# Rescheduled software pipeline in the second half: new stage orders for ramp and steady state, deferred tail of the last stage, later block loads, swapped order of the two time-mix products

A Trainium2 kernel in Tile, reviewed for correctness before it was run.

## The reference

~~~python
import numpy as np
import jax
import jax.numpy as jnp
def _softmax(x, axis=-1):
    return jax.nn.softmax(x, axis=axis)
def _gelu(x):
    return jax.nn.gelu(x, approximate=True)
def _silu(x):
    return jax.nn.silu(x)
def _sigmoid(x):
    return jax.nn.sigmoid(x)
def _layernorm(x, axis=-1, eps=1e-05):
    m = jnp.mean(x, axis=axis, keepdims=True)
    v = jnp.var(x, axis=axis, keepdims=True)
    return (x - m) / jnp.sqrt(v + eps)
def _scatter_add(tgt, idx, src, axis=0):
    return tgt.at[idx].add(src)
def _segment_sum(src, seg, n):
    return jax.ops.segment_sum(src, seg, n)
kernel_name = 'mk_sandwich_d2_jaxref_r4_745088'
def setup_inputs(seed: int=0):
    np.random.seed(seed)
    _w = jnp.asarray
    def _L0_attn_setup():
        import jax, jax.numpy as jnp
        import numpy as np
        EMBED_DIM = 256
        NUM_HEADS = 16
        HEAD_DIM = EMBED_DIM // NUM_HEADS
        key = jax.random.key(seed)
        k1, k2, k3 = jax.random.split(key, 3)
        inputs = jax.random.normal(k1, (4, 512, EMBED_DIM), dtype=jnp.float32)
        rotation_params = jax.random.normal(k2, (NUM_HEADS, HEAD_DIM), dtype=jnp.float32)
        entangle_params = jax.random.normal(k3, (NUM_HEADS, HEAD_DIM), dtype=jnp.float32)
        return {'inputs': inputs, 'rotation_params': rotation_params, 'entangle_params': entangle_params}
    _L0_attn_in = _L0_attn_setup()
    def _L0_ffn_setup():
        import jax, jax.numpy as jnp
        import numpy as np
        DIM = 256
        def _reference_tuple_inner(x, W_r, W_k, W_v, mu_r, mu_k):
            B, T, C = x.shape
            x_prev = jnp.concatenate([jnp.zeros((B, 1, C), x.dtype), x[:, :-1, :]], axis=1)
            xr = mu_r * x + (1.0 - mu_r) * x_prev
            xk = mu_k * x + (1.0 - mu_k) * x_prev
            r = jax.nn.sigmoid(jnp.einsum('btc,dc->btd', xr, W_r))
            k = jnp.einsum('btc,dc->btd', xk, W_k)
            k_act = jnp.square(jax.nn.relu(k))
            out = r * jnp.einsum('btc,dc->btd', k_act, W_v)
            new_state = x[:, -1, :]
            return (out, new_state)
        key = jax.random.key(seed)
        ks = jax.random.split(key, 6)
        B, T, C = (8, 512, DIM)
        x = jax.random.normal(ks[0], (B, T, C), dtype=jnp.float32)
        s = 1.0 / np.sqrt(C)
        W_r = jax.random.uniform(ks[1], (C, C), jnp.float32, -s, s)
        W_k = jax.random.uniform(ks[2], (C, C), jnp.float32, -s, s)
        W_v = jax.random.uniform(ks[3], (C, C), jnp.float32, -s, s)
        mu_r = jax.random.uniform(ks[4], (C,), jnp.float32)
        mu_k = jax.random.uniform(ks[5], (C,), jnp.float32)
        return {'x': x, 'W_r': W_r, 'W_k': W_k, 'W_v': W_v, 'mu_r': mu_r, 'mu_k': mu_k}
    _L0_ffn_in = _L0_ffn_setup()
    def _L1_attn_setup():
        import jax, jax.numpy as jnp
        import numpy as np
        D_MODEL = 256
        NHEAD = 8
        HEAD_DIM = D_MODEL // NHEAD
        D_FF = 1024
        EPS_ATTN = 1e-06
        EPS_LN = 1e-05
        def _layernorm(x, g, b):
            mu = jnp.mean(x, axis=-1, keepdims=True)
            var = jnp.var(x, axis=-1, keepdims=True)
            return (x - mu) * jax.lax.rsqrt(var + EPS_LN) * g + b
        def _linear_attention(q, k, v):
            Q = jax.nn.elu(q) + 1.0
            K = jax.nn.elu(k) + 1.0
            v_length = v.shape[1]
            v = v / v_length
            KV = jnp.einsum('nshd,nshv->nhdv', K, v)
            Z = 1.0 / (jnp.einsum('nlhd,nhd->nlh', Q, K.sum(axis=1)) + EPS_ATTN)
            out = jnp.einsum('nlhd,nhdv,nlh->nlhv', Q, KV, Z) * v_length
            return out
        key = jax.random.key(seed)
        ks = jax.random.split(key, 12)
        s = 1.0 / np.sqrt(D_MODEL)
        sf = 1.0 / np.sqrt(D_FF)
        return {'x': jax.random.normal(ks[0], (2, 1024, D_MODEL), jnp.float32), 'wq': jax.random.normal(ks[1], (D_MODEL, D_MODEL), jnp.float32) * s, 'wk': jax.random.normal(ks[2], (D_MODEL, D_MODEL), jnp.float32) * s, 'wv': jax.random.normal(ks[3], (D_MODEL, D_MODEL), jnp.float32) * s, 'w1': jax.random.normal(ks[4], (D_FF, D_MODEL), jnp.float32) * s, 'b1': jnp.zeros((D_FF,), jnp.float32), 'w2': jax.random.normal(ks[5], (D_MODEL, D_FF), jnp.float32) * sf, 'b2': jnp.zeros((D_MODEL,), jnp.float32), 'g1': jnp.ones((D_MODEL,), jnp.float32), 'be1': jnp.zeros((D_MODEL,), jnp.float32), 'g2': jnp.ones((D_MODEL,), jnp.float32), 'be2': jnp.zeros((D_MODEL,), jnp.float32)}
    _L1_attn_in = _L1_attn_setup()
    def _L1_ffn_setup():
        import jax, jax.numpy as jnp
        import numpy as np
        DIM = 256
        HIDDEN = 768
        SCALE = 1.0 / 127.0
        def _dequant(w_int, dtype):
            return w_int.astype(dtype) * jnp.asarray(SCALE, dtype)
        key = jax.random.key(seed)
        k_x, k_g, k_u, k_d = jax.random.split(key, 4)
        x = jax.random.normal(k_x, (4, 512, DIM), dtype=jnp.float32)
        w_gate = jax.random.randint(k_g, (HIDDEN, DIM), -127, 128, dtype=jnp.int32)
        w_up = jax.random.randint(k_u, (HIDDEN, DIM), -127, 128, dtype=jnp.int32)
        w_down = jax.random.randint(k_d, (DIM, HIDDEN), -127, 128, dtype=jnp.int32)
        return {'x': x, 'w_gate': w_gate, 'w_up': w_up, 'w_down': w_down}
    _L1_ffn_in = _L1_ffn_setup()
    _d = {'L0_attn_inputs': _L0_attn_in['inputs'], 'L0_attn_rotation_params': _L0_attn_in['rotation_params'], 'L0_attn_entangle_params': _L0_attn_in['entangle_params'], 'L0_ffn_W_r': _L0_ffn_in['W_r'], 'L0_ffn_W_k': _L0_ffn_in['W_k'], 'L0_ffn_W_v': _L0_ffn_in['W_v'], 'L0_ffn_mu_r': _L0_ffn_in['mu_r'], 'L0_ffn_mu_k': _L0_ffn_in['mu_k'], 'L1_attn_wq': _L1_attn_in['wq'], 'L1_attn_wk': _L1_attn_in['wk'], 'L1_attn_wv': _L1_attn_in['wv'], 'L1_attn_w1': _L1_attn_in['w1'], 'L1_attn_b1': _L1_attn_in['b1'], 'L1_attn_w2': _L1_attn_in['w2'], 'L1_attn_b2': _L1_attn_in['b2'], 'L1_attn_g1': _L1_attn_in['g1'], 'L1_attn_be1': _L1_attn_in['be1'], 'L1_attn_g2': _L1_attn_in['g2'], 'L1_attn_be2': _L1_attn_in['be2'], 'L1_ffn_w_gate': _L1_ffn_in['w_gate'], 'L1_ffn_w_up': _L1_ffn_in['w_up'], 'L1_ffn_w_down': _L1_ffn_in['w_down']}
    _x0 = _d['L0_attn_inputs']
    _d['L0_attn_inputs'] = jax.random.normal(jax.random.fold_in(jax.random.key(seed), 1), (4, 2048, 256), dtype=_x0.dtype)
    del _x0
    return _d
def reference(L0_attn_inputs, L0_attn_rotation_params, L0_attn_entangle_params, L0_ffn_W_r, L0_ffn_W_k, L0_ffn_W_v, L0_ffn_mu_r, L0_ffn_mu_k, L1_attn_wq, L1_attn_wk, L1_attn_wv, L1_attn_w1, L1_attn_b1, L1_attn_w2, L1_attn_b2, L1_attn_g1, L1_attn_be1, L1_attn_g2, L1_attn_be2, L1_ffn_w_gate, L1_ffn_w_up, L1_ffn_w_down):
    def _L0_attn_ref(inputs, rotation_params, entangle_params):
        import jax, jax.numpy as jnp
        import numpy as np
        EMBED_DIM = 256
        NUM_HEADS = 16
        HEAD_DIM = EMBED_DIM // NUM_HEADS
        B, T, _ = inputs.shape
        x = inputs.reshape(B, T, NUM_HEADS, HEAD_DIM).transpose(0, 2, 1, 3)
        q = x * rotation_params[None, :, None, :]
        k = x * entangle_params[None, :, None, :]
        v = x
        scale = 1.0 / np.sqrt(HEAD_DIM).astype(np.float32)
        attn_scores = jnp.einsum('bhid,bhjd->bhij', q, k) * scale
        attn_weights = jax.nn.softmax(attn_scores, axis=-1)
        out = jnp.einsum('bhij,bhjd->bhid', attn_weights, v)
        out = out.transpose(0, 2, 1, 3).reshape(B, T, EMBED_DIM)
        return out
    def _L0_ffn_ref(x, W_r, W_k, W_v, mu_r, mu_k):
        import jax, jax.numpy as jnp
        import numpy as np
        DIM = 256
        def _reference_tuple_inner(x, W_r, W_k, W_v, mu_r, mu_k):
            B, T, C = x.shape
            x_prev = jnp.concatenate([jnp.zeros((B, 1, C), x.dtype), x[:, :-1, :]], axis=1)
            xr = mu_r * x + (1.0 - mu_r) * x_prev
            xk = mu_k * x + (1.0 - mu_k) * x_prev
            r = jax.nn.sigmoid(jnp.einsum('btc,dc->btd', xr, W_r))
            k = jnp.einsum('btc,dc->btd', xk, W_k)
            k_act = jnp.square(jax.nn.relu(k))
            out = r * jnp.einsum('btc,dc->btd', k_act, W_v)
            new_state = x[:, -1, :]
            return (out, new_state)
        return _reference_tuple_inner(x, W_r, W_k, W_v, mu_r, mu_k)[0]
    def _L1_attn_ref(x, wq, wk, wv, w1, b1, w2, b2, g1, be1, g2, be2):
        import jax, jax.numpy as jnp
        import numpy as np
        D_MODEL = 256
        NHEAD = 8
        HEAD_DIM = D_MODEL // NHEAD
        D_FF = 1024
        EPS_ATTN = 1e-06
        EPS_LN = 1e-05
        def _layernorm(x, g, b):
            mu = jnp.mean(x, axis=-1, keepdims=True)
            var = jnp.var(x, axis=-1, keepdims=True)
            return (x - mu) * jax.lax.rsqrt(var + EPS_LN) * g + b
        def _linear_attention(q, k, v):
            Q = jax.nn.elu(q) + 1.0
            K = jax.nn.elu(k) + 1.0
            v_length = v.shape[1]
            v = v / v_length
            KV = jnp.einsum('nshd,nshv->nhdv', K, v)
            Z = 1.0 / (jnp.einsum('nlhd,nhd->nlh', Q, K.sum(axis=1)) + EPS_ATTN)
            out = jnp.einsum('nlhd,nhdv,nlh->nlhv', Q, KV, Z) * v_length
            return out
        N, L, C = x.shape
        x2 = _layernorm(x, g1, be1)
        q = (x2 @ wq.T).reshape(N, L, NHEAD, HEAD_DIM)
        k = (x2 @ wk.T).reshape(N, L, NHEAD, HEAD_DIM)
        v = (x2 @ wv.T).reshape(N, L, NHEAD, HEAD_DIM)
        msg = _linear_attention(q, k, v).reshape(N, L, C)
        x = x + msg
        x2 = _layernorm(x, g2, be2)
        h = jax.nn.gelu(x2 @ w1.T + b1, approximate=False)
        x = x + (h @ w2.T + b2)
        return x
    def _L1_ffn_ref(x, w_gate, w_up, w_down):
        import jax, jax.numpy as jnp
        import numpy as np
        DIM = 256
        HIDDEN = 768
        SCALE = 1.0 / 127.0
        def _dequant(w_int, dtype):
            return w_int.astype(dtype) * jnp.asarray(SCALE, dtype)
        wg = _dequant(w_gate, x.dtype)
        wu = _dequant(w_up, x.dtype)
        wd = _dequant(w_down, x.dtype)
        gate = jnp.einsum('bsd,hd->bsh', x, wg)
        up = jnp.einsum('bsd,hd->bsh', x, wu)
        h = jax.nn.silu(gate) * up
        return jnp.einsum('bsh,dh->bsd', h, wd)
    x = L0_attn_inputs
    x = x + _layernorm(_L0_attn_ref(_layernorm(x, axis=-1), L0_attn_rotation_params, L0_attn_entangle_params), axis=-1)
    x = x + _layernorm(_L0_ffn_ref(_layernorm(x, axis=-1), L0_ffn_W_r, L0_ffn_W_k, L0_ffn_W_v, L0_ffn_mu_r, L0_ffn_mu_k), axis=-1)
    x = x + _layernorm(_L1_attn_ref(_layernorm(x, axis=-1), L1_attn_wq, L1_attn_wk, L1_attn_wv, L1_attn_w1, L1_attn_b1, L1_attn_w2, L1_attn_b2, L1_attn_g1, L1_attn_be1, L1_attn_g2, L1_attn_be2), axis=-1)
    x = x + _layernorm(_L1_ffn_ref(_layernorm(x, axis=-1), L1_ffn_w_gate, L1_ffn_w_up, L1_ffn_w_down), axis=-1)
    return x
_drawn_inputs = setup_inputs
def setup_inputs(seed=0):
    import zlib
    import numpy as np
    out = dict(_drawn_inputs(seed))
    spreads = {'L1_attn_b1': (0.0, 0.34),
     'L1_attn_b2': (0.0, 0.1),
     'L1_attn_g1': (1.0, 0.6),
     'L1_attn_be1': (0.0, 0.1),
     'L1_attn_g2': (1.0, 0.2),
     'L1_attn_be2': (0.0, 0.348)}
    factors = {'L1_attn_wq': 8.0, 'L1_attn_wk': 8.0}
    for name, (base, spread) in spreads.items():
        noise = np.random.default_rng([zlib.crc32(name.encode()), seed]).standard_normal(out[name].shape)
        drawn = base * np.exp(spread * noise) if base else spread * noise
        out[name] = jnp.asarray(drawn.astype(out[name].dtype))
    for name, factor in factors.items():
        out[name] = (out[name] * factor).astype(out[name].dtype)
    return out
~~~

## The kernel before

This version passed the check below.

~~~python
from contextlib import ExitStack
import numpy as np
import concourse.bass as bass
import concourse.tile as tile
from concourse import mybir
from concourse._compat import with_exitstack
from concourse.masks import make_identity
FP = mybir.dt.float32
FR = mybir.dt.float32r
I32 = mybir.dt.int32
AF = mybir.ActivationFunctionType
ALU = mybir.AluOpType
AX = mybir.AxisListType
PSUM = bass.MemoryType.PSUM
P = 128
C = 256
CC = C // P
EPS_LN = 1e-5
EPS_ATTN = 1e-6
DEQUANT = float(np.float32(1.0 / 127.0))
HD = 16
GH = 4
HROWS = 64
VW = HD + 1
IB = 512
LEAD = 20
VLAG = 2
class InOrder:
    def __init__(self, tc, engine):
        self._tc, self._engine = tc, engine
    def __getattr__(self, name):
        method = getattr(self._engine, name)
        return lambda *args, **kw: self._tc.keep_in_program_order(method(*args, **kw))
@with_exitstack
def sandwich_kernel(ctx: ExitStack, tc: tile.TileContext, a: dict, out: bass.AP):
    nc = tc.nc
    B, T, _ = a["x"].shape
    NIT = T // P
    NBLK = T // IB
    NTILE = B * NIT
    NG = C // (HD * GH)
    FF = a["w1T"].shape[1]
    HID = a["wgT"].shape[1]
    NF = FF // P
    NHID = HID // P
    const = ctx.enter_context(tc.tile_pool(name="const", bufs=1))
    dram = ctx.enter_context(tc.tile_pool(name="dram", bufs=1, space=bass.MemoryType.DRAM))
    x_rows = a["x"].rearrange("b (t p) c -> p (b t) c", p=P)
    out_rows = out.rearrange("b (t p) c -> p (b t) c", p=P)
    mids = [
        [dram.tile([P, 4, C], FP, tag=f"mid{b}_{k}", name=f"mid{b}_{k}") for k in range(NBLK)]
        for b in range(B)
    ]
    ident = const.tile([P, P], FP, tag="ident", name="ident")
    make_identity(nc, ident)
    neghalf = const.tile([P, NIT], FP, tag="neghalf", name="neghalf")
    nc.gpsimd.memset(neghalf, -0.5)
    qk_scale = const.tile([P, NG], FP, tag="qk_scale", name="qk_scale")
    for i, src in enumerate((a["rot"], a["ent"])):
        nc.scalar.dma_start(
            out=qk_scale[64 * i : 64 * i + 64, :],
            in_=src.rearrange("(n h) d -> (h d) n", h=GH),
        )
    nc.vector.tensor_scalar(
        qk_scale[:64, :], qk_scale[:64, :], 1.0 / float(np.sqrt(HD)), None, ALU.mult
    )
    def vec(name, n):
        t = const.tile([P, n], FP, tag=name, name=name)
        nc.scalar.dma_start(out=t, in_=a[name].rearrange("(c p) -> p c", p=P))
        return t
    mu_r, mu_k = vec("mu_r", CC), vec("mu_k", CC)
    g1, be1, g2, be2 = (vec(n, CC) for n in ("g1", "be1", "g2", "be2"))
    b1 = vec("b1", NF)
    b2 = const.tile([P, C], FP, tag="b2", name="b2")
    nc.scalar.dma_start(out=b2, in_=a["b2"].partition_broadcast(P))
    om_r = const.tile([P, CC], FP, tag="om_r", name="om_r")
    om_k = const.tile([P, CC], FP, tag="om_k", name="om_k")
    for om, mu in ((om_r, mu_r), (om_k, mu_k)):
        nc.vector.tensor_scalar(om, mu, -1.0, 1.0, ALU.mult, ALU.add)
    def weight(pool, name, rows, cols):
        t = pool.tile([P, rows // P, cols], FP, tag=name, name=name)
        nc.scalar.dma_start(out=t, in_=a[name].rearrange("(c p) d -> p c d", p=P))
        return t
    WrT, WkT, WvT, wqT = (weight(const, n, C, C) for n in ("WrT", "WkT", "WvT", "wqT"))
    wkv = const.tile([P, CC, 2 * C], FP, tag="wkv", name="wkv")
    for i, n in enumerate(("wkT", "wvT")):
        nc.scalar.dma_start(
            out=wkv[:, :, i * C : (i + 1) * C], in_=a[n].rearrange("(c p) d -> p c d", p=P)
        )
    w1T = weight(const, "w1T", C, FF)
    w2T = weight(const, "w2T", FF, C)
    def ln_stats(pool, srcs, tag, dve=nc.vector):
        n = len(srcs)
        st = pool.tile([P, n, 6], FP, tag=f"{tag}_st", name=f"{tag}_st")
        mv = pool.tile([P, n, 2], FP, tag=f"{tag}_mv", name=f"{tag}_mv")
        ve = pool.tile([P, n], FP, tag=f"{tag}_ve", name=f"{tag}_ve")
        rs = pool.tile([P, n], FP, tag=f"{tag}_rs", name=f"{tag}_rs")
        for i, s in enumerate(srcs):
            dve.bn_stats(st[:, i, :], s)
            dve.bn_aggr(mv[:, i, :], st[:, i, :])
        dve.tensor_scalar(ve, mv[:, :, 1], EPS_LN, None, ALU.add)
        nc.gpsimd.tensor_tensor(rs, ve, neghalf[:, :n], ALU.pow)
        return mv, rs
    def ln_apply(dst, src, mv, rs, i, dve=nc.vector):
        dve.tensor_scalar(
            dst, src, mv[:, i, 0:1], rs[:, i : i + 1], ALU.subtract, ALU.mult
        )
    with ExitStack() as s:
        att = s.enter_context(tc.tile_pool(name="att", bufs=1))
        att2 = s.enter_context(tc.tile_pool(name="att2", bufs=2))
        ppool = s.enter_context(tc.tile_pool(name="probs", bufs=3))
        ps_1 = s.enter_context(tc.tile_pool(name="ps_1", bufs=3, space=PSUM))
        ps_2 = s.enter_context(tc.tile_pool(name="ps_2", bufs=2, space=PSUM))
        ps_a = s.enter_context(tc.tile_pool(name="ps_a", bufs=1, space=PSUM))
        pe, act, dve = (InOrder(tc, e) for e in (nc.tensor, nc.scalar, nc.vector))
        NGB = B * NG
        STEPS = NIT * NBLK
        xs, xps, qs, ks, xms, picks = {}, [], [], [], [], []
        for r in range(2):
            xp = att.tile([P, NIT, GH * VW + 32 - VW], FP, tag=f"xp{r}", name=f"xp{r}")
            nc.gpsimd.memset(xp, 1.0)
            xps.append(xp)
            qs.append([att.tile([P, T], FR, tag=f"q{r}{p}", name=f"q{r}{p}") for p in range(2)])
            ks.append([att.tile([P, T], FR, tag=f"k{r}{p}", name=f"k{r}{p}") for p in range(2)])
            xm = att.tile([P, 4, P], FR, tag=f"xm{r}", name=f"xm{r}")
            nc.gpsimd.memset(xm.bitcast(FP), 0.0)
            xms.append(xm)
        for p in range(2):
            pick = att.tile([P, P], FR, tag=f"pick{p}", name=f"pick{p}")
            nc.gpsimd.memset(pick.bitcast(FP), 0.0)
            for i in range(2):
                r0 = 64 * i + 32 * p
                nc.gpsimd.memset(pick.bitcast(FP)[r0 : r0 + 2, :], 1.0)
            picks.append(pick)
        stats, maxima, mrows, outs, accs, probs, scores = {}, {}, {}, {}, {}, {}, {}
        def heads(n):
            return xps[n % 2][:, :, : GH * VW].rearrange("p t (h d) -> p t h d", d=VW)
        def load(b):
            xs[b] = att2.tile([P, NIT, C], FP, tag="x", name="x")
            for k in range(NBLK):
                nc.sync.dma_start(
                    out=xs[b][:, 4 * k : 4 * k + 4, :],
                    in_=x_rows[:, b * NIT + 4 * k : b * NIT + 4 * k + 4, :],
                )
        def prep_stats(b, it):
            if it == 0:
                stats[b] = [
                    att2.tile([P, NIT] + more, FP, tag=f"lnx_{t}", name=f"lnx_{t}")
                    for t, more in (("nm", []), ("rs", []), ("mv", [2]), ("st", [6]))
                ]
            nm, rs, mv, st = stats[b]
            dve.bn_stats(st[:, it, :], xs[b][:, it, :])
            dve.bn_aggr(mv[:, it, :], st[:, it, :])
            if it % 4 == 3:
                t = slice(it - 3, it + 1)
                dve.tensor_scalar(nm[:, t], mv[:, t, 0], -1.0, None, ALU.mult)
                nc.gpsimd.tensor_scalar(rs[:, t], mv[:, t, 1], EPS_LN, None, ALU.add)
                nc.gpsimd.tensor_tensor(rs[:, t], rs[:, t], neghalf[:, :4], ALU.pow)
        def prep_x(n, blk):
            b, g = divmod(n, NG)
            nm, rs = stats[b][:2]
            for i in range(4 * blk, 4 * blk + 4):
                nc.gpsimd.tensor_scalar(
                    heads(n)[:, i, :, :HD],
                    xs[b][:, i, g * GH * HD : (g + 1) * GH * HD].rearrange(
                        "p (h d) -> p h d", d=HD
                    ),
                    nm[:, i : i + 1],
                    rs[:, i : i + 1],
                    ALU.add,
                    ALU.mult,
                )
        def prep_xd(n, blk):
            b, g = divmod(n, NG)
            nm, rs = stats[b][:2]
            xd = att.tile([P, 4, 2, GH * HD], FP, tag="xd", name="xd")
            for i in range(4):
                it = 4 * blk + i
                xh = xs[b][:, it, g * GH * HD : (g + 1) * GH * HD]
                nc.gpsimd.tensor_scalar(
                    xd[:, i],
                    xh.unsqueeze(1).broadcast_to([P, 2, GH * HD]),
                    nm[:, it : it + 1],
                    rs[:, it : it + 1],
                    ALU.add,
                    ALU.mult,
                )
            return xd
        def split(n, blk, tick):
            pending[tick] = n, blk, prep_xd(n, blk)
        def prep_qk(n, blk, xd, t):
            for i in range(4):
                pe.transpose(t[:, i, :], xd[:, i].rearrange("p a c -> p (a c)"), ident)
            return lambda: parts_qk(n, blk, t)
        def parts_qk(n, blk, t):
            t = t.rearrange("p i c -> p (i c)")
            scale = qk_scale[:, n % NG : n % NG + 1]
            hi = att2.tile([P, IB], FR, tag="hi", name="hi")
            lo = att2.tile([P, IB], FR, tag="lo", name="lo")
            xe = att.tile([P, IB], FP, tag="xe", name="xe")
            act.activation(hi, t, AF.Copy, scale=scale)
            act.activation(xe, t, AF.Copy, scale=scale)
            nc.gpsimd.tensor_tensor(lo, xe, hi.bitcast(FP), ALU.subtract)
            cols = slice(blk * IB, (blk + 1) * IB)
            for p in range(2):
                for r in range(4):
                    for dst, part, c0 in (
                        (qs[n % 2][p], (hi, lo, hi, lo)[r], 32 * p),
                        (ks[n % 2][p], (hi, hi, lo, lo)[r], 64 + 32 * p),
                    ):
                        nc.sync.dma_start(
                            out=dst.bitcast(FP)[r::4, cols], in_=part.bitcast(FP)[c0 : c0 + 32, :]
                        )
        def product(out, lhs, l0, rhs, r0, half, last):
            rows = slice(HROWS * half, HROWS * (half + 1))
            pe.matmul(
                out, lhsT=lhs[rows, l0 : l0 + P], rhs=rhs[rows, r0 : r0 + IB], start=True, stop=last
            )
        def pass1(st, h):
            n, i = divmod(st, STEPS)
            it, jq = divmod(i, NBLK)
            blk = it // 4
            if it % 4 == 0 and (n, blk) not in maxima:
                maxima[n, blk] = att2.tile([P, 4, GH, NBLK], FP, tag="mx", name="mx")
            t = ps_1.tile([P, IB], FP, tag="s", name="s")
            pair, half = divmod(h, 2)
            product(t, qs[n % 2][pair], it * P, ks[n % 2][pair], jq * IB, half, True)
            dve.tensor_reduce(maxima[n, blk][:, it % 4, h, jq : jq + 1], t, AX.X, ALU.max)
        def pass2(st, h, part):
            n, i = divmod(st, STEPS)
            iq, jt = divmod(i, NIT)
            pair, half = divmod(h, 2)
            if part == 0:
                if half == 0:
                    scores[pair] = ps_2.tile([P, 2, IB], FP, tag="w", name="w")
                product(
                    scores[pair][:, half, :],
                    ks[n % 2][pair],
                    jt * P,
                    qs[n % 2][pair],
                    iq * IB,
                    half,
                    False,
                )
                return
            rows = slice(HROWS * half, HROWS * (half + 1))
            pe.matmul(
                scores[pair][:, half, :],
                lhsT=picks[pair][rows, :],
                rhs=mrows[n, iq][rows, :],
                start=False,
                stop=True,
            )
            if half == 1:
                p = ppool.tile([P, 2, IB], FP, tag=f"p{pair}", name=f"p{pair}")
                act.activation(p, scores.pop(pair), AF.Exp)
                probs[st, pair] = p
        def max_parts(n, blk):
            xm = xms[blk % 2]
            nm = att2.tile([P, 4, 2, 2], FP, tag="nm", name="nm")
            dve.tensor_reduce(
                nm.rearrange("p t a s -> p t (a s)"),
                maxima.pop((n, blk)),
                AX.X,
                ALU.max,
                negate=True,
            )
            parts = xm.rearrange("p t (s a k) -> p t a s k", s=2, a=4)[:, :, :2]
            dve.tensor_copy(parts[..., 0], nm)
            dve.tensor_tensor(
                parts[..., 1], nm, parts.bitcast(FP)[..., 0], ALU.subtract
            )
        def max_rows(n, blk, t):
            xm = xms[blk % 2]
            for i in range(4):
                pe.transpose(t[:, i, :], xm.bitcast(FP)[:, i, :], ident)
            m = att2.tile([P, IB], FR, tag="mrow", name="mrow")
            mrows[n, blk] = m
            return lambda: act.copy(m, t.rearrange("p i c -> p (i c)"))
        def values(st):
            n, i = divmod(st, STEPS)
            iq, jt = divmod(i, NIT)
            if jt == 0:
                accs[n, iq] = ps_a.tile([P, IB], FP, tag="acc", name="acc")
            acc = accs[n, iq]
            for h in range(GH):
                pe.matmul(
                    acc[32 * h : 32 * h + 32, :],
                    lhsT=xps[n % 2][:, jt, h * VW : h * VW + 32],
                    rhs=probs[st, h // 2][:, h % 2, :],
                    start=(jt == 0),
                    stop=(jt == NIT - 1),
                )
            for pair in range(2):
                probs.pop((st, pair))
        def evacuate(n, iq):
            o = att2.tile([P, IB], FP, tag="oT", name="oT")
            act.copy(o, accs.pop((n, iq)))
            return o
        def finish(n, iq, o):
            b, g = divmod(n, NG)
            t = ps_1.tile([P, 4, GH, 32], FP, tag="s", name="ot")
            for i in range(4):
                pe.transpose(
                    t[:, i, :, :].rearrange("p h d -> p (h d)"), o[:, i * P : (i + 1) * P], ident
                )
            rec = att2.tile([P, 4, GH], FP, tag="rec", name="rec")
            dve.reciprocal(rec, t[:, :, :, HD])
            if g == 0 and iq == 0:
                outs[b] = att.tile([P, NIT, C], FP, tag="attn", name="attn")
            dst = outs[b][:, 4 * iq : 4 * iq + 4, g * GH * HD : (g + 1) * GH * HD]
            dve.tensor_tensor(
                dst.rearrange("p i (h d) -> p i h d", d=HD),
                t[:, :, :, :HD],
                rec.unsqueeze(3).broadcast_to([P, 4, GH, HD]),
                ALU.mult,
            )
            if g == NG - 1:
                attn = outs[b][:, 4 * iq : 4 * iq + 4, :]
                st, mv, rs = (
                    att2.tile([P, 4] + more, FP, tag=f"lno_{t}", name=f"lno_{t}")
                    for t, more in (("st", [6]), ("mv", [2]), ("rs", []))
                )
                def sums(i):
                    dve.bn_stats(st[:, i, :], attn[:, i, :])
                    dve.bn_aggr(mv[:, i, :], st[:, i, :])
                def end():
                    nc.gpsimd.tensor_scalar(rs, mv[:, :, 1], EPS_LN, None, ALU.add)
                    nc.gpsimd.tensor_tensor(rs, rs, neghalf[:, :4], ALU.pow)
                    for i in range(4):
                        ln_apply(attn[:, i, :], attn[:, i, :], mv, rs, i, nc.gpsimd)
                    xb = xs[b][:, 4 * iq : 4 * iq + 4, :]
                    nc.gpsimd.tensor_tensor(xb, xb, attn, ALU.add)
                    nc.sync.dma_start(out=mids[b][iq], in_=xb)
                for i in range(4):
                    at(now[0] + 1 + i, lambda i=i: sums(i))
                at(now[0] + 4, end)
        later, now, pending, rows, done = {}, [0], {}, [], []
        def at(tick, fn):
            later.setdefault(tick, []).append(fn)
        load(0)
        load(1)
        for blk in range(NBLK):
            for i in range(4):
                prep_stats(0, 4 * blk + i)
            t = ps_2.tile([P, 2, 4, P], FP, tag="w", name="t")
            prep_qk(0, blk, prep_xd(0, blk), t[:, 1])()
        for blk in range(NBLK):
            prep_x(0, blk)
        for n in range(1, NGB):
            t0 = (n - 1) * STEPS + LEAD + VLAG + 4
            if n % NG == 0:
                if n > NG:
                    at(t0 - 3 * STEPS, lambda b=n // NG: load(b))
                for it in range(NIT):
                    at(t0 - 20 + it, lambda b=n // NG, it=it: prep_stats(b, it))
            for blk in range(NBLK):
                t = (n - 1) * STEPS + 25 + 8 * blk
                at(t - 3, lambda n=n, blk=blk, t=t: split(n, blk, t))
                at(t + 1, lambda n=n, blk=blk: prep_x(n, blk))
        order = (
            ((1, 3), (2, 0), (3, 0), (2, 1), (3, 1), (1, 0))
            + ((1, 1), (2, 2), (3, 2), (2, 3), (1, 2), (3, 3))
        )
        for tick in range(NGB * STEPS + LEAD + VLAG):
            now[0] = tick
            st1, st2 = tick, tick - LEAD
            if st2 >= VLAG:
                st = st2 - VLAG
                values(st)
                if st % NIT == NIT - 1:
                    n, iq = st // STEPS, st % STEPS // NIT
                    done.append((n, iq, evacuate(n, iq)))
            for kind, h in order:
                if kind == 1 and st1 < NGB * STEPS:
                    pass1(st1, h)
                if kind > 1 and 0 <= st2 < NGB * STEPS:
                    pass2(st2, h, kind - 2)
            if st1 < NGB * STEPS and st1 % 16 == 15:
                n, blk = st1 // STEPS, st1 % STEPS // 16
                max_parts(n, blk)
                rows.append((n, blk))
            turned = []
            if (tick % 16 == 1 and rows) or tick in pending:
                t = ps_2.tile([P, 2, 4, P], FP, tag="w", name="t")
                if tick % 16 == 1 and rows:
                    turned.append(max_rows(*rows.pop(), t[:, 0]))
                if tick in pending:
                    turned.append(prep_qk(*pending.pop(tick), t[:, 1]))
            if tick % 16 == 1 and done:
                finish(*done.pop())
            for fn in turned:
                fn()
            for fn in later.pop(tick, []):
                fn()
        finish(*done.pop())
        while later:
            now[0] = min(later)
            for fn in later.pop(now[0]):
                fn()
    pe, act, dve = (InOrder(tc, e) for e in (nc.tensor, nc.scalar, nc.vector))
    wpool = ctx.enter_context(tc.tile_pool(name="wpool", bufs=1))
    wq = {
        n: wpool.tile([P, rows // P, cols], FP, tag=n, name=n)
        for n, rows, cols in (("wgT", C, HID), ("wuT", C, HID), ("wdT", HID, C))
    }
    NB = B * NBLK
    LAG_A, LAG_B, LAG_I = 2, 2 + NBLK, 3 + NBLK
    blocks = ctx.enter_context(tc.tile_pool(name="blocks", bufs=LAG_I + 2))
    quer = ctx.enter_context(tc.tile_pool(name="quer", bufs=LAG_B - LAG_A + 1))
    small = ctx.enter_context(tc.tile_pool(name="small", bufs=LAG_B - LAG_A + 2))
    one = ctx.enter_context(tc.tile_pool(name="one", bufs=1))
    two = ctx.enter_context(tc.tile_pool(name="two", bufs=2))
    three = ctx.enter_context(tc.tile_pool(name="three", bufs=3))
    ps_t = ctx.enter_context(tc.tile_pool(name="ps_t", bufs=2, space=PSUM))
    ps_m = ctx.enter_context(tc.tile_pool(name="ps_m", bufs=4, space=PSUM))
    ps_kv = ctx.enter_context(tc.tile_pool(name="ps_kv", bufs=1, space=PSUM))
    def convert(name):
        wi = one.tile(list(wq[name].shape), I32, tag="gT", name="wi")
        nc.sync.dma_start(out=wi, in_=a[name].rearrange("(c p) d -> p c d", p=P))
        dve.tensor_scalar(wq[name], wi, DEQUANT, None, ALU.mult)
    kvms, vs = [], []
    for r in range(2):
        kvm = one.tile([P, CC, P + 4], FP, tag=f"kvm{r}", name=f"kvm{r}")
        nc.gpsimd.memset(kvm, 0.0)
        kvms.append(kvm)
        v = one.tile([P, CC, P + 4], FP, tag=f"v{r}", name=f"v{r}")
        nc.gpsimd.memset(v, 1.0 / T)
        vs.append(v)
    def mm_tile():
        return ps_m.tile([P, IB], FP, tag="m", name="m")
    def linear(dst, lhs, rhs, n):
        for c in range(n):
            pe.matmul(dst, lhsT=lhs(c), rhs=rhs(c), start=(c == 0), stop=(c == n - 1))
    def sums(src, tag, pool=two):
        return ln_stats(pool, [src[:, i, :] for i in range(4)], tag, dve)
    def apply(dst, src, stats):
        for i in range(4):
            ln_apply(dst[:, i, :], src[:, i, :], *stats, i, dve)
    def norm(dst, src, stats):
        mv, rs = stats
        nb = two.tile([P, 4], FP, tag="nb", name="nb")
        nc.gpsimd.tensor_tensor(nb, mv[:, :, 0], rs, ALU.mult)
        nc.gpsimd.tensor_scalar(nb, nb, -1.0, None, ALU.mult)
        for i in range(4):
            act.activation(
                dst[:, i, :],
                src[:, i, :],
                AF.Identity,
                bias=nb[:, i : i + 1],
                scale=rs[:, i : i + 1],
            )
    def to_channels(src, evac):
        for c in range(CC):
            t = ps_t.tile([P, 4, P], FP, tag="t", name="t")
            for i in range(4):
                pe.transpose(t[:, i, :], src[:, i, c * P : (c + 1) * P], ident)
            evac(c, t.rearrange("p i k -> p (i k)"))
    def block_tile(tag):
        return (three if tag == "h" else two).tile([P, 4, C], FP, tag=tag, name=tag)
    def residual(x, o):
        for i in range(4):
            nc.gpsimd.tensor_tensor(x[:, i, :], x[:, i, :], o[:, i, :], ALU.add)
    def elu1(dst, src, n):
        e = three.tile([P, IB], FP, tag="tmp", name="elu")
        dve.tensor_scalar(e[:, :n], src, 0.0, None, ALU.min)
        act.activation(e[:, :n], e[:, :n], AF.Exp)
        dve.scalar_tensor_tensor(dst, src, 0.0, e[:, :n], ALU.max, ALU.add)
    xs, before, queries, kvacc, tails = {}, {}, {}, {}, {}
    def load(j):
        xs[j] = blocks.tile([P, 4, C], FP, tag="x", name="x")
        nc.sync.dma_start(out=xs[j], in_=mids[j // NBLK][j % NBLK])
    def stage_f(j):
        x = xs[j]
        st = sums(x, "lnf")
        yield "sums"
        h = block_tile("h")
        norm(h, x, st)
        yield "norm"
        hT = one.tile([P, CC, IB + 1], FP, tag="hT", name="hT")
        if j % NBLK == 0:
            dve.memset(hT[:, :, 0:1], 0.0)
        else:
            dve.tensor_copy(hT[:, :, 0:1], tails[j - 1])
        to_channels(h, lambda c, t: act.copy(hT[:, c, 1 : IB + 1], t))
        tails[j] = two.tile([P, CC, 1], FP, tag="tail", name="tail")
        dve.tensor_copy(tails[j], hT[:, :, IB : IB + 1])
        yield "turn"
        mixed = []
        for mu, om, nm in ((mu_r, om_r, "xr"), (mu_k, om_k, "xk")):
            m = one.tile([P, CC, IB], FP, tag=nm, name=nm)
            for c in range(CC):
                w = three.tile([P, IB], FP, tag="tmp", name="shift")
                act.activation(w, hT[:, c, 0:IB], AF.Copy, scale=om[:, c : c + 1])
                dve.scalar_tensor_tensor(
                    m[:, c, :], hT[:, c, 1 : IB + 1], mu[:, c : c + 1], w, ALU.mult, ALU.add
                )
            mixed.append(m)
        xr, xk = mixed
        yield "mix"
        ka = one.tile([P, CC, IB], FP, tag="ka", name="ka")
        for d in range(CC):
            kp = mm_tile()
            linear(kp, lambda c: WkT[:, c, d * P : (d + 1) * P], lambda c: xk[:, c, :], CC)
            act.activation(ka[:, d, :], kp, AF.Relu)
            nc.gpsimd.tensor_tensor(ka[:, d, :], ka[:, d, :], ka[:, d, :], ALU.mult)
            yield f"k{d}"
        r = one.tile([P, 4, C], FP, tag="r", name="r")
        for i in range(4):
            rp = mm_tile()
            linear(
                rp[:, :C], lambda c: xr[:, c, i * P : (i + 1) * P], lambda c: WrT[:, c, :], CC
            )
            act.activation(r[:, i, :], rp[:, :C], AF.Sigmoid)
        yield "r"
        o = block_tile("o")
        for i in range(4):
            vp = mm_tile()
            linear(
                vp[:, :C], lambda c: ka[:, c, i * P : (i + 1) * P], lambda c: WvT[:, c, :], CC
            )
            dve.tensor_tensor(o[:, i, :], vp[:, :C], r[:, i, :], ALU.mult)
        yield "v"
        st = sums(o, "lno")
        yield "osums"
        apply(o, o, st)
        residual(x, o)
        yield "x"
    def affine(dst, g, be):
        return lambda c, t: act.activation(
            dst[:, c, :], t, AF.Identity, bias=be[:, c : c + 1], scale=g[:, c : c + 1]
        )
    def stage_a(j):
        x, k = xs[j], j % NBLK
        before[j] = st = sums(x, "lna", small)
        yield "sums"
        h = block_tile("h")
        norm(h, x, st)
        st = sums(h, "lnz")
        yield "norm"
        norm(h, h, st)
        yield "norm2"
        zT = two.tile([P, CC, IB], FP, tag="zT", name="zT")
        to_channels(h, affine(zT, g1, be1))
        yield "turn"
        queries[j] = QT = quer.tile([P, CC, IB], FP, tag="QT", name="QT")
        for d in range(CC):
            qp = mm_tile()
            linear(qp, lambda c: wqT[:, c, d * P : (d + 1) * P], lambda c: zT[:, c, :], CC)
            elu1(QT[:, d, :], qp, IB)
            yield f"q{d}"
        if k == 0:
            kvacc[0] = [ps_kv.tile([P, P + 4], FP, tag=f"kv{c}", name=f"kv{c}") for c in range(CC)]
        kv = kvacc[0]
        def gather(i, K, V):
            for c in range(CC):
                pe.matmul(
                    kv[c],
                    lhsT=K[:, c * P : (c + 1) * P],
                    rhs=V[:, c, :],
                    start=(k == 0 and i == 0),
                    stop=(k == NBLK - 1 and i == 3),
                )
        last = None
        for i in range(4):
            kvp = mm_tile()
            linear(kvp, lambda c: zT[:, c, i * P : (i + 1) * P], lambda c: wkv[:, c, :], CC)
            K = two.tile([P, C], FP, tag="K", name="K")
            elu1(K, kvp[:, :C], C)
            V = vs[i % 2]
            act.activation(
                V[:, :, :P],
                kvp[:, C:].rearrange("p (c d) -> p c d", c=CC),
                AF.Copy,
                scale=1.0 / T,
            )
            if last:
                gather(*last)
            last = i, K, V
            yield f"kv{i}"
        gather(*last)
        if k == NBLK - 1:
            kvm = kvms[j // NBLK % 2]
            for c in range(CC):
                for g in range(4):
                    rows = slice(32 * g, 32 * g + 32)
                    dve.tensor_copy(kvm[rows, c, rows], kv[c][rows, rows])
                    dve.tensor_copy(
                        kvm[rows, c, P + g : P + g + 1], kv[c][rows, P + g : P + g + 1]
                    )
        yield "kv4"
    def stage_b(j):
        x, kvm, QT = xs[j], kvms[j // NBLK % 2], queries.pop(j)
        mv, rs = before.pop(j)
        hb = two.tile([P, 4, C], FP, tag="hb", name="hb")
        for i in range(4):
            ln_apply(hb[:, i, :], x[:, i, :], mv, rs, i, nc.gpsimd)
        yield "pre"
        for i in range(4):
            mp = mm_tile()
            m3 = mp[:, : CC * (P + 4)].rearrange("p (c k) -> p c k", c=CC)
            for c in range(CC):
                pe.matmul(
                    m3[:, c, :],
                    lhsT=QT[:, c, i * P : (i + 1) * P],
                    rhs=kvm[:, c, :],
                    start=True,
                    stop=True,
                )
            zr = two.tile([P, CC, 4], FP, tag="zr", name="zr")
            dve.tensor_scalar(zr, m3[:, :, P : P + 4], EPS_ATTN / T, None, ALU.add)
            dve.reciprocal(zr, zr)
            msg = three.tile([P, C], FP, tag="msg", name="msg")
            dve.tensor_tensor(
                msg.rearrange("p (c h v) -> p c h v", c=CC, h=4),
                m3[:, :, :P].rearrange("p c (h v) -> p c h v", h=4),
                zr.unsqueeze(3).broadcast_to([P, CC, 4, 32]),
                ALU.mult,
            )
            nc.gpsimd.tensor_tensor(hb[:, i, :], hb[:, i, :], msg, ALU.add)
        yield "msg"
        st = sums(hb, "lnb")
        yield "sums"
        z = block_tile("h")
        norm(z, hb, st)
        yield "norm"
        zT = two.tile([P, CC, IB], FP, tag="zT", name="zT")
        to_channels(z, affine(zT, g2, be2))
        yield "turn"
        hf = one.tile([P, NF, IB], FP, tag="hf", name="hf")
        for f in range(NF):
            fp = mm_tile()
            linear(fp, lambda c: w1T[:, c, f * P : (f + 1) * P], lambda c: zT[:, c, :], CC)
            act.activation(hf[:, f, :], fp, AF.Gelu, bias=b1[:, f : f + 1])
            if f % 2:
                yield f"up{f // 2}"
        o = block_tile("o")
        for i in range(4):
            yp = mm_tile()
            linear(yp[:, :C], lambda f: hf[:, f, i * P : (i + 1) * P], lambda f: w2T[:, f, :], NF)
            dve.tensor_tensor(o[:, i, :], yp[:, :C], b2, ALU.add)
            nc.gpsimd.tensor_tensor(o[:, i, :], o[:, i, :], hb[:, i, :], ALU.add)
            yield f"down{i}"
        st = sums(o, "lno")
        yield "osums"
        apply(o, o, st)
        residual(x, o)
        yield "x"
    def stage_i(j):
        x = xs.pop(j)
        st = sums(x, "lni")
        yield "sums"
        h = block_tile("h")
        norm(h, x, st)
        yield "norm"
        hT = two.tile([P, CC, IB], FP, tag="zT", name="hT")
        to_channels(h, lambda c, t: dve.tensor_copy(hT[:, c, :], t))
        yield "turn"
        gT = one.tile([P, NHID, IB], FP, tag="gT", name="gT")
        for f in range(NHID):
            gp, up = mm_tile(), mm_tile()
            for w, dst in ((wq["wgT"], gp), (wq["wuT"], up)):
                linear(dst, lambda c: w[:, c, f * P : (f + 1) * P], lambda c: hT[:, c, :], CC)
            gs = three.tile([P, IB], FP, tag="tmp", name="gs")
            act.activation(gs, gp, AF.Silu)
            dve.tensor_tensor(gT[:, f, :], gs, up, ALU.mult)
            yield f"gate{f}"
        o = block_tile("o")
        for i in range(4):
            yp = mm_tile()
            linear(
                yp[:, :C],
                lambda f: gT[:, f, i * P : (i + 1) * P],
                lambda f: wq["wdT"][:, f, :],
                NHID,
            )
            act.copy(o[:, i, :], yp[:, :C])
            yield f"down{i}"
        st = sums(o, "lno")
        yield "osums"
        apply(o, o, st)
        residual(x, o)
        nc.sync.dma_start(out=out_rows[:, 4 * j : 4 * j + 4, :], in_=x)
        yield "x"
    FULL = (
        "b:msg f:turn i:turn i:gate0 a:turn f:mix i:gate1 b:sums i:gate2 f:k0 b:norm i:gate3 f:k1 "
        "b:turn i:gate4 i:gate5 f:r b:up0 f:v b:up1 f:osums b:up2 f:x b:up3 a:q0 b:down0 a:q1 "
        "next:a.sums b:down1 b:down2 next:a.norm b:down3 a:kv0 next:b.pre i:down0 b:osums a:kv1 "
        "i:down1 b:x a:kv2 next:a.norm2 i:down2 next:i.sums a:kv3 next:f.sums i:down3 a:kv4 "
        "next:i.norm next:f.norm i:osums i:x"
    )
    RAMP = (
        "f:turn f:mix a:turn a:q0 a:q1 f:k0 f:k1 a:kv0 a:kv1 f:r a:kv2 f:v a:kv3 next:f.sums a:kv4 "
        "f:osums next:f.norm f:x next:a.sums next:a.norm next:a.norm2 next:b.pre"
    )
    MAKE = {"f": (stage_f, 0), "a": (stage_a, LAG_A), "b": (stage_b, LAG_B), "i": (stage_i, LAG_I)}
    live = {}
    def step(p, stage, part):
        make, lag = MAKE[stage]
        j = p - lag
        if not 0 <= j < NB:
            return
        if (stage, j) not in live:
            live[stage, j] = make(j)
        name = next(live[stage, j])
        assert name == part, (stage, j, name, part)
    for j in range(2):
        load(j)
    step(0, "f", "sums")
    step(0, "f", "norm")
    for p in range(NB + LAG_I):
        if p < 3:
            convert(("wgT", "wuT", "wdT")[p])
        for item in (RAMP if p < LAG_B else FULL).split():
            stage, part = item.split(":")
            if stage == "next":
                stage, part = part.split(".")
                step(p + 1, stage, part)
            else:
                step(p, stage, part)
        if p + 2 < NB:
            load(p + 2)
_PLAIN = {
    "x": "L0_attn_inputs",
    "rot": "L0_attn_rotation_params",
    "ent": "L0_attn_entangle_params",
    "mu_r": "L0_ffn_mu_r",
    "mu_k": "L0_ffn_mu_k",
    "b1": "L1_attn_b1",
    "b2": "L1_attn_b2",
    "g1": "L1_attn_g1",
    "be1": "L1_attn_be1",
    "g2": "L1_attn_g2",
    "be2": "L1_attn_be2",
}
_TRANSPOSED = {
    "WrT": "L0_ffn_W_r",
    "WkT": "L0_ffn_W_k",
    "WvT": "L0_ffn_W_v",
    "wqT": "L1_attn_wq",
    "wkT": "L1_attn_wk",
    "wvT": "L1_attn_wv",
    "w1T": "L1_attn_w1",
    "w2T": "L1_attn_w2",
    "wgT": "L1_ffn_w_gate",
    "wuT": "L1_ffn_w_up",
    "wdT": "L1_ffn_w_down",
}
def kernel(**inputs):
    import concourse.bacc as bacc
    from concourse.bass_utils import run_bass_kernel_spmd
    nc = bacc.Bacc("TRN2", target_bir_lowering=False, num_devices=1)
    arrays, aps = {}, {}
    def give(name, array):
        array = np.ascontiguousarray(array)
        arrays[f"in_{name}"] = array
        aps[name] = nc.dram_tensor(
            f"in_{name}", array.shape, mybir.dt.from_np(array.dtype), kind="ExternalInput"
        ).ap()
    for name, key in _PLAIN.items():
        give(name, np.asarray(inputs[key]))
    for name, key in _TRANSPOSED.items():
        give(name, np.asarray(inputs[key]).T)
    out = nc.dram_tensor("out", arrays["in_x"].shape, FP, kind="ExternalOutput").ap()
    with tile.TileContext(nc) as tc:
        sandwich_kernel(tc, aps, out)
    r = run_bass_kernel_spmd(nc, [arrays], core_ids=[0])
    return r.results[0]["out"]
~~~

## The change

The second half interleaves four stages (f, a, b, i) over 16 blocks by walking a string of stage parts. The change reorders those strings so that the tensor engine always has independent matmuls while the vector and scalar engines finish norms and activations. It moves the last stage's closing norm and store into the following period with a new `last:` prefix and, in `FULL`, places the block load right after the store that frees its buffer. It also makes `xk` before `xr`, because `k0` and `k1` need it first.

~~~diff
--- before.py
+++ after.py
@@ -486,18 +486,18 @@
         tails[j] = two.tile([P, CC, 1], FP, tag="tail", name="tail")
         dve.tensor_copy(tails[j], hT[:, :, IB : IB + 1])
         yield "turn"
         mixed = []
-        for mu, om, nm in ((mu_r, om_r, "xr"), (mu_k, om_k, "xk")):
+        for mu, om, nm in ((mu_k, om_k, "xk"), (mu_r, om_r, "xr")):
             m = one.tile([P, CC, IB], FP, tag=nm, name=nm)
             for c in range(CC):
                 w = three.tile([P, IB], FP, tag="tmp", name="shift")
                 act.activation(w, hT[:, c, 0:IB], AF.Copy, scale=om[:, c : c + 1])
                 dve.scalar_tensor_tensor(
                     m[:, c, :], hT[:, c, 1 : IB + 1], mu[:, c : c + 1], w, ALU.mult, ALU.add
                 )
             mixed.append(m)
-        xr, xk = mixed
+        xk, xr = mixed
         yield "mix"
         ka = one.tile([P, CC, IB], FP, tag="ka", name="ka")
         for d in range(CC):
             kp = mm_tile()
@@ -682,17 +682,17 @@
         residual(x, o)
         nc.sync.dma_start(out=out_rows[:, 4 * j : 4 * j + 4, :], in_=x)
         yield "x"
     FULL = (
-        "b:msg f:turn i:turn i:gate0 a:turn f:mix i:gate1 b:sums i:gate2 f:k0 b:norm i:gate3 f:k1 "
-        "b:turn i:gate4 i:gate5 f:r b:up0 f:v b:up1 f:osums b:up2 f:x b:up3 a:q0 b:down0 a:q1 "
-        "next:a.sums b:down1 b:down2 next:a.norm b:down3 a:kv0 next:b.pre i:down0 b:osums a:kv1 "
-        "i:down1 b:x a:kv2 next:a.norm2 i:down2 next:i.sums a:kv3 next:f.sums i:down3 a:kv4 "
-        "next:i.norm next:f.norm i:osums i:x"
+        "f:turn i:turn b:msg i:gate0 a:turn last:i.osums f:mix i:gate1 b:sums last:i.x load i:gate2 f:k0 "
+        "b:norm i:gate3 f:k1 f:r b:turn i:gate4 b:up0 i:gate5 f:v b:up1 f:osums b:up2 f:x b:up3 "
+        "a:q0 next:f.sums b:down0 a:q1 next:a.sums b:down1 next:f.norm b:down2 next:a.norm b:down3 "
+        "a:kv0 next:b.pre i:down0 b:osums a:kv1 i:down1 b:x a:kv2 next:a.norm2 i:down2 next:i.sums "
+        "a:kv3 i:down3 a:kv4 next:i.norm"
     )
     RAMP = (
-        "f:turn f:mix a:turn a:q0 a:q1 f:k0 f:k1 a:kv0 a:kv1 f:r a:kv2 f:v a:kv3 next:f.sums a:kv4 "
-        "f:osums next:f.norm f:x next:a.sums next:a.norm next:a.norm2 next:b.pre"
+        "load f:turn a:turn f:mix a:q0 next:a.sums a:q1 f:k0 next:a.norm f:k1 a:kv0 next:f.sums a:kv1 "
+        "next:a.norm2 a:kv2 next:f.norm a:kv3 f:r a:kv4 f:v f:osums f:x next:b.pre"
     )
     MAKE = {"f": (stage_f, 0), "a": (stage_a, LAG_A), "b": (stage_b, LAG_B), "i": (stage_i, LAG_I)}
     live = {}
     def step(p, stage, part):
@@ -703,24 +703,25 @@
         if (stage, j) not in live:
             live[stage, j] = make(j)
         name = next(live[stage, j])
         assert name == part, (stage, j, name, part)
-    for j in range(2):
-        load(j)
+    load(0)
     step(0, "f", "sums")
     step(0, "f", "norm")
-    for p in range(NB + LAG_I):
+    for p in range(NB + LAG_I + 1):
         if p < 3:
             convert(("wgT", "wuT", "wdT")[p])
         for item in (RAMP if p < LAG_B else FULL).split():
+            if item == "load":
+                if p + 1 < NB:
+                    load(p + 1)
+                continue
             stage, part = item.split(":")
-            if stage == "next":
+            at = p
+            if stage in ("next", "last"):
+                at = p + 1 if stage == "next" else p - 1
                 stage, part = part.split(".")
-                step(p + 1, stage, part)
-            else:
-                step(p, stage, part)
-        if p + 2 < NB:
-            load(p + 2)
+            step(at, stage, part)
 _PLAIN = {
     "x": "L0_attn_inputs",
     "rot": "L0_attn_rotation_params",
     "ent": "L0_attn_entangle_params",
~~~

## The check

The check is the build for the chip, then a run in the instruction-level simulator with its race detector on. The run must end, and the outputs must be finite and agree with the reference within bounds. The ways it can end:

A. it passes
B. a data race: two accesses to the same memory (SBUF, PSUM or DRAM) that nothing orders, a PSUM bank conflict among them
C. a semaphore race: a wait that different increments can meet, or an increment or clear that is not ordered with a wait and can change what the wait sees
D. deadlock or hang: instructions wait on each other for ever, whether the build finds the cycle, the simulator stops, or the run times out
E. NaN or inf turns up in an output or on the way
F. wrong values: finite, but they differ from the reference by more than the check allows
G. a read of memory that was never written or still holds another tile's data, or an access out of bounds
H. the build refuses the kernel: no space, an operand or instruction that the hardware rules do not allow, or a check of the builder such as low-precision accumulation
I. the chip stops the program with an error

## The review, before the run

`pe`, `act` and `dve` are `InOrder` wrappers, so each of those engines runs in the order of the strings. A tile's first write must therefore never wait for a release that lies behind it on the same engines. That makes slot counts per tag, walked in string order, the main risk.

**Generator order.** Every stage still meets its parts in sequence.
- f: `sums norm` come from the previous period, then `turn mix k0 k1 r v osums x`.
- i: `down3` falls in period p, and `last:i.osums` and `last:i.x` in p+1.
- The range is extended to `NB + LAG_I + 1` = 24, so block 15 ends at p=23.
- `at` shadows the earlier scheduling function, but only after the attention phase has drained `later`.

**Tag `x`, 9 slots.** `last:i.x` in period p finishes block p-8, then `load` brings p+1. Live blocks are p-7 to p+1, exactly 9. `next:f.sums` follows the load. Safe.

**Tag `h`, 3 slots.** f, a and i are live at period start and freed by their turns. b's `z` lives only between `b:norm` and `b:turn`, before `next:f.norm`. Maximum 3. Safe.

**Tag `o`, 2 slots.** i's tile now lives into the next period, but `last:i.x` precedes `f:v`, and `f:x` precedes `b:down0`. Maximum 2. Safe.

**Single buffers.** `xk` and `xr` are read by k0/k1 and r before the next `f:mix`. `gT` is free after `down3`, before the next `gate0`. `hb` has two slots, and `next:b.pre` comes after `b:down3`. Safe.

**PSUM.** Two `t`, four `m` and two `kv` banks make 8, unchanged.

**Data order.** `b:x` precedes `next:i.sums` for the same block. `kvm` of a batch is finished one period before b's first `msg`. The swap of `xk, xr` is consistent with its unpacking. Numerics are unchanged.

**Tag `zT`, 2 slots. This place deserves the least trust.** Three stages share it:
- a's `zT`, written at `a:turn` and read through `a:kv3`;
- b's `zT`, written at `b:turn` and read through `b:up3`;
- i's `hT = two.tile(..., tag="zT", name="hT")`, written at `i:turn` and read by all six gates.

Take p=7, the first period with all three active (a on block 5, b on block 1, i on block 0). `i:turn` takes one slot and `a:turn` the other. Then comes `f:r b:turn i:gate4 b:up0 i:gate5`.

At `b:turn` the scalar engine's affine write is the first write of a third `zT`. It needs a slot that comes free either after `i:gate5`'s matmuls or after `a:kv3`'s. Both lie later on the tensor engine than `b:up0`. But `b:up0` runs `linear(fp, ..., lambda c: zT[:, c, :], CC)` on that very `zT`.

The chain closes:
- the affine write waits for `gate5`'s matmuls;
- those wait behind `b:up0` in tensor-engine order;
- `b:up0` waits for the affine write.

The earlier order was `b:turn i:gate4 i:gate5 f:r b:up0`. It also had three claimants, but between `b:turn` and the release stood only gate4 and gate5. They need 2 + 2 = 4 `m` tiles, exactly the `ps_m` depth. The tensor engine could therefore finish both while the scalar engine waited, and the slot came free. Moving `b:up0` ahead of `i:gate5` removes that escape, and no reordering is available because all matmuls pass through `pe`.

p=6 is unaffected, since i is on block -1 and skipped. Periods 7 to 17 all contain the cycle. The scheduler should find it while building, before any simulation.

Chances: A 4%, B 1%, C 0.5%, D 92%, E 0.5%, F 0.5%, G 0.5%, H 1%, I 0%.

Forecast: D.

## The result

The version deadlocked.

~~~text
DeadlockException: Deadlock detected!
Tile x_37601 (needed by I-37602, InstDMACopy from kernel.py::472) is waiting for a slot of tag 'x' (without tag= or offset=, a tile's tag is its name) of pool 'blocks' (bufs=9); all of that tag's slots are held by x_35197, x_35224, x_35348, x_35515, x_35753, x_35989, x_36225, x_36575, x_37043.
Tile hb_37887 (needed by I-37888, InstTensorScalarPtr from kernel.py::105) is waiting for a slot of tag 'hb' (without tag= or offset=, a tile's tag is its name) of pool 'two' (bufs=2); all of that tag's slots are held by hb_36827, hb_37329.
Tile zT_37099 (needed by I-37105, InstActivation from kernel.py::33) is waiting for a slot of tag 'zT' (without tag= or offset=, a tile's tag is its name) of pool 'two' (bufs=2); all of that tag's slots are held by hT_36934, zT_36993.
If the tiles on a line above must be live at the same time, raise bufs= for their tag or give some of them another tag.
  line 766, in kernel: with tile.TileContext(nc) as tc:
~~~

## The repair

A later version passed the same check. Against the failing version:

~~~diff
--- before.py
+++ after.py
@@ -540,7 +540,7 @@
         yield "norm"
         norm(h, h, st)
         yield "norm2"
-        zT = two.tile([P, CC, IB], FP, tag="zT", name="zT")
+        zT = three.tile([P, CC, IB], FP, tag="zT", name="zT")
         to_channels(h, affine(zT, g1, be1))
         yield "turn"
         queries[j] = QT = quer.tile([P, CC, IB], FP, tag="QT", name="QT")
@@ -592,7 +592,7 @@
     def stage_b(j):
         x, kvm, QT = xs[j], kvms[j // NBLK % 2], queries.pop(j)
         mv, rs = before.pop(j)
-        hb = two.tile([P, 4, C], FP, tag="hb", name="hb")
+        hb = one.tile([P, 4, C], FP, tag="hb", name="hb")
         for i in range(4):
             ln_apply(hb[:, i, :], x[:, i, :], mv, rs, i, nc.gpsimd)
         yield "pre"
@@ -624,7 +624,7 @@
         z = block_tile("h")
         norm(z, hb, st)
         yield "norm"
-        zT = two.tile([P, CC, IB], FP, tag="zT", name="zT")
+        zT = three.tile([P, CC, IB], FP, tag="zT", name="zT")
         to_channels(z, affine(zT, g2, be2))
         yield "turn"
         hf = one.tile([P, NF, IB], FP, tag="hf", name="hf")
@@ -653,7 +653,7 @@
         h = block_tile("h")
         norm(h, x, st)
         yield "norm"
-        hT = two.tile([P, CC, IB], FP, tag="zT", name="hT")
+        hT = three.tile([P, CC, IB], FP, tag="zT", name="hT")
         to_channels(h, lambda c, t: dve.tensor_copy(hT[:, c, :], t))
         yield "turn"
         gT = one.tile([P, NHID, IB], FP, tag="gT", name="gT")
~~~

## Which parts matter

Each of these was run through the same check:

- only the part of the repair at lines 543 to 543 (from `zT = two.tile([P, CC, IB], FP, tag="zT", name="zT")`) of the failing version: was refused by the build ("ValueError: Not enough space for pool "three" with 33 kb per partition, max_allocated=0 in MemoryType.SB. There was 22.625 kb per partition left /   Pool allocated at kernel.py:414 /   line 767, in kernel: sandwich_kernel(tc, aps, out)")
- only the part of the repair at lines 627 to 627 (from `zT = two.tile([P, CC, IB], FP, tag="zT", name="zT")`) of the failing version: was refused by the build ("ValueError: Not enough space for pool "three" with 33 kb per partition, max_allocated=0 in MemoryType.SB. There was 22.625 kb per partition left /   Pool allocated at kernel.py:414 /   line 767, in kernel: sandwich_kernel(tc, aps, out)")
- only the part of the repair at lines 656 to 656 (from `hT = two.tile([P, CC, IB], FP, tag="zT", name="hT")`) of the failing version: was refused by the build ("ValueError: Not enough space for pool "three" with 33 kb per partition, max_allocated=0 in MemoryType.SB. There was 22.625 kb per partition left /   Pool allocated at kernel.py:414 /   line 767, in kernel: sandwich_kernel(tc, aps, out)")
- the repair without its part at lines 543 to 543 (from `zT = two.tile([P, CC, IB], FP, tag="zT", name="zT")`) of the failing version: was refused by the build ("ValueError: Not enough space for pool "three" with 33 kb per partition, max_allocated=0 in MemoryType.SB. There was 26.625 kb per partition left /   Pool allocated at kernel.py:414 /   line 767, in kernel: sandwich_kernel(tc, aps, out)")
- the repair without its part at lines 595 to 595 (from `hb = two.tile([P, 4, C], FP, tag="hb", name="hb")`) of the failing version: was refused by the build ("ValueError: Not enough space for pool "three" with 33 kb per partition, max_allocated=0 in MemoryType.SB. There was 30.625 kb per partition left /   Pool allocated at kernel.py:414 /   line 767, in kernel: sandwich_kernel(tc, aps, out)")
- the repair without its part at lines 627 to 627 (from `zT = two.tile([P, CC, IB], FP, tag="zT", name="zT")`) of the failing version: was refused by the build ("ValueError: Not enough space for pool "three" with 33 kb per partition, max_allocated=0 in MemoryType.SB. There was 26.625 kb per partition left /   Pool allocated at kernel.py:414 /   line 767, in kernel: sandwich_kernel(tc, aps, out)")

## Why

Three stages draw tiles of tag `zT` from pool `two`, which has two slots. Stage i writes its tile (named `hT`) at `i:turn` and last reads it in `i:gate5`. Stage a writes at `a:turn` and last reads in `a:kv3`. Stage b writes at `b:turn` and reads from `b:up0` to `b:up3`.

The new `FULL` string places these parts in this order: `i:turn`, `a:turn`, `b:turn`, `i:gate4`, `b:up0`, `i:gate5`, and much later `a:kv3`. Both holders are therefore written before the waiter, and both are last read after `b:up0`. The cycle has three links:

- The first affine activation of `b:turn` is the first write of b's `zT`. It needs a slot, so it waits for `gate5` or `kv3`.
- Matmuls go through `pe`, which is in order, so both `gate5` and `kv3` wait behind `b:up0`.
- `b:up0` reads b's `zT`, so it waits for the affine activation.

The tool's `zT` line shows this: `zT_37099` is needed by an `InstActivation`, and the slots are held by `hT_36934` (i) and `zT_36993` (a).

The trip can be counted. With `NBLK` = 4, `LAG_B` is 6 and `LAG_I` is 7. The gaps between the nine held `x` numbers are 27, 124, 167, 238, 236, 236, 350, 468. That is a ramp still filling, so they fit blocks 0 to 8, and `x_37043` is then the load of p = 7. `hT_36934` and `zT_36993` come just before it and `zT_37099` just after, as `i:turn`, `a:turn`, `load`, `b:turn` do. p = 7 is the first trip with a, b and i all active.

The old string had the same three claimants but read `b:turn i:gate4 i:gate5 f:r b:up0`. The tensor engine could finish `gate5` while the scalar engine waited, and i's slot came free. Putting `b:up0` before `i:gate5` closed the ring. The swap of `xk` and `xr` has no part in it.

The other two lines of the message follow from the `zT` line. In code order `x_37601` is the load of p = 8, after `last:i.x`, which needs the stalled gates. `hb_37887` is a still later `b.pre`, after the stalled `b` parts that read `hb_36827`. The repair confirms this: it leaves `x` at nine slots, cuts `hb` from two to one, and passes.

The repair's cure is the move of all three `zT` tiles to pool `three`. With three slots for three claimants, b's first write waits for neither `gate5` nor `kv3`. This removes the cycle and keeps the schedule. It does not merely quiet the check.

The `hb` line pays for the space. A `zT` tile takes 2 × 512 × 4 bytes = 4 KB per partition, so pool `three` grows from 21 to 33 KB. Without the `hb` line 30.625 KB is left and the build refuses. With it, another 4 KB is saved, giving 34.625 KB.

Every partial run shown stopped on space. A tag left in `two` as well keeps its 8 KB there. The runs that leave out line 543, 595 or 627 show that the rest of the repair does not fit without that line; no run shows which line breaks the cycle. The repair without line 656, and the `hb` line alone, are not run. Moving `i:gate5` ahead of `b:up0` in `FULL` should also open the ring, by the argument above (not run). Whether trips 8 to 17 would each have stuck is not shown either.

## On a chip

No program reached a chip, because the build stopped. The same waits, if they were emitted, would leave the tensor and scalar engines waiting on each other for ever; the Trainium skill's page "Debugging Trainium Hangs" lists an unsatisfiable set of dependencies or semaphore waits as a cause of kernel hangs. That is an inference from the page and the code, with no chip run behind it.

## The review in hindsight

The review was right in letter, tag and cycle. The step that decided it was listing the three claimants of `zT` with their last readers and then placing those readers against `b:up0` in tensor-engine order. It did not stop at "three claimants, two slots", which was equally true of the passing version. It asked what lay between `b:turn` and the first release, and found that the old order put only gate4 and gate5 there, which fit the four `m` tiles.

Its trip, p = 7, agrees with the tile numbers. Its verdict that `x` is safe at nine slots also stands, although the tool prints an `x` line: the repair left that count alone. The statement that periods 7 to 17 all contain the cycle follows from the code, but the build stopped before it could show more than the first.

## What to carry to other kernels

When the order of interleaved stages changes, list for each shared tag every claimant's first write and last read, and put them in the order of each in-order engine. More claimants than slots may still run where a holder's last read comes before the waiting tile's first reader on that engine, but check also that nothing up to that last read needs the stalled engine (here the four `m` tiles had to suffice); moving one part across that point can make a deadlock. In a message with several waiting tiles, look for the one whose wait closes a ring before raising any `bufs=`: here the repair left the count of one listed tag alone and lowered another's. An extra slot must also fit in its memory (here SBUF), so work out the bytes with it.
